# A change to a kernel

A Trainium2 kernel in raw Bass. Each change is traced through the code before it is run; then its result is given, and at the end why.

## The inputs

The reference program's inputs, by name, type and shape:

~~~text
x: float32 [8, 512, 512]
ctx_512: float32 [8, 64, 128]
L0_xattn_Wq: float32 [512, 512]
L0_xattn_Wkv_expand: float32 [1024, 128]
L0_xattn_Wout: float32 [512, 512]
L0_ffn_router_w: float32 [8, 512]
L0_ffn_wg: float32 [8, 512, 256]
L0_ffn_wu: float32 [8, 512, 256]
L0_ffn_wd: float32 [8, 256, 512]
L0_ffn_sg_w: float32 [512, 256]
L0_ffn_sg_b: float32 [256]
L0_ffn_su_w: float32 [512, 256]
L0_ffn_su_b: float32 [256]
L0_ffn_sd_w: float32 [256, 512]
L0_ffn_sd_b: float32 [512]
~~~

## The kernel

This version passes the check below. Parts that the changes do not touch are left out, as marked.

~~~python
import concourse.bass as bass
from concourse import mybir
from contextlib import ExitStack
F32 = mybir.dt.float32
F16 = mybir.dt.float16
I32 = mybir.dt.int32
U32 = mybir.dt.uint32
ALU = mybir.AluOpType
ACT = mybir.ActivationFunctionType
AX = mybir.AxisListType
P = 128
B, S, H = 8, 512, 512
NH, HD = 16, 32
SK, L = 64, 128
E, I = 8, 256
C = H // P
CI = I // P
PAIRS = NH // 2
HPC = P // HD
TPB = S // P
T = B * S // P
TOKENS = T * P
SLOTS = 2 * T + E - 1
VW = HD + 1
ROW = H + E
Y_RING = 4
ADD_BEHIND = 6
LAG = 6
ROUTE_AT = 10
HOT_AT = ROUTE_AT + 7
# ... lines 31 to 36 stand in the diff
GU = C * 2 * I
WE = GU + CI * H
PIECE = 512
PIECES = WE // PIECE
W_UP = 2.0 ** 14
X_UP = 2.0 ** 11
# ... lines 43 to 45 left out
XW = 1.0 / (X_UP * W_UP)
M_CTX, M_WK, M_WV, M_WQ, M_WO, M_GU, M_DOWN, M_BIAS, M_R = range(9)
N_MAG = 9
MAGS = N_MAG - M_WO
(S_K, S_V, S_EXP, S_X1, S_GU, S_HID, S_BASE, S_R, S_TMP, S_TMP2) = range(10)
N_SC = 10
def xattn_moe(nc, x, ctxT, wqT, wkT, wvT, woT, routerT, experts, shared, sh_b, sd_b, out):
    xn_dram = nc.dram_tensor("normed_tokens", [TOKENS, ROW], F32, kind="Internal").ap()
# ... lines 54 to 56 left out
    with stack:
        def sb(name, shape, dt=F32):
            return stack.enter_context(nc.sbuf_tensor(name, shape, dt))
        def sem(name):
            return stack.enter_context(nc.semaphore(name))
# ... lines 62 to 70 left out
        ctx_sb, wk_sb, wv_sb, wq_raw, wo_raw, sh_raw, r_raw = staged
        ctx_sb = ctx_sb.rearrange("p (b d k) -> p b d k", b=B, d=2)
        w_sh = sb("w_sh", [P, 2, WE], F16)
        w_q = sb("w_q", [P, 2, C * H], F16)
        w_o = sb("w_o", [P, 2, C * H], F16)
        w_r = sb("w_r", [P, 2, C * E], F16)
        sizes = (C * B * SK, B * PAIRS * HD, C * HPC * SK, PAIRS * 2 * VW)
        kv_store = sb("kv_store", [P, sum(sizes)])[:, :]
        k_all, v_all, k_bd, v_bd = [kv_store[:, sum(sizes[:n]):sum(sizes[:n + 1])].bitcast(F16) for n in range(4)]
        k_all = k_all.rearrange("p (v c k) -> p v c k", v=2, c=C)
        v_all = v_all.rearrange("p (v b r d) -> p v b r d", v=2, b=B, r=PAIRS)
        k_bd = k_bd.rearrange("p (v c h k) -> p v c h k", v=2, c=C, h=HPC)
        v_bd = v_bd.rearrange("p (v r h w) -> p v r h w", v=2, r=PAIRS, h=2)
        bd_flat = kv_store[:, sum(sizes[:2]):]
# ... lines 85 to 91 stand in the diff
        mag_max = sb("mag_max", [MAGS, 2])
        mag_diag = sb("mag_diag", [MAGS, 2, MAGS])
        ones_rows = sb("ones_rows", [MAGS, P])
        pow2 = sb("pow2", [P, N_MAG])
        inv2 = sb("inv2", [P, N_MAG])
        sc = sb("sc", [P, N_SC])
        emag = sb("emag", [P, 3])
        emax = sb("emax", [P, 3])
        epow = sb("epow", [P, E, 2])
        einv = sb("einv", [P, E, 2])
        esc = sb("esc", [P, E, 2])
        x_in = sb("x_in", [P, 4, ROW])
        xn1 = sb("xn1", [P, H])
        xn1T = sb("xn1T", [P, 2, C, P], F16)
        qT = sb("qT", [P, 2, C, P], F16)
        probs = sb("probs", [P, NH, SK])
        probsT = sb("probsT", [P, 2, PAIRS, P], F16)
        attn = sb("attn", [P, NH, HD])
        attnT = sb("attnT", [P, 2, C, P], F16)
        xy = sb("xy", [P, 2, H])
        x1, base = xy[:, 0, :], xy[:, 1, :]
        xn2 = sb("xn2", [P, 2, ROW])
        xn2T = sb("xn2T", [P, 2, C, P], F16)
# ... lines 115 to 121 stand in the diff
        stats = sb("stats", [P, 2, 6])
        moments = sb("moments", [P, 2, 2])
        rstd = sb("rstd", [P, 2, 3])
        recip = sb("recip", [P, NH])
        head_max = sb("head_max", [P, NH])
        logits = sb("logits", [P, T, E])
        TE = T * E
# ... lines 129 to 132 left out
        te = dict(t=T, e=E)
# ... lines 134 to 164 left out
        GATE_BANK, UP_BANK, DOWN_BANK, XG_BANK, RANK_BANK, HOT_BANK = (5, 7), (2, 3), (0, 1), (4, 6), 4, 6
# ... lines 166 to 169 left out
        y_w_terms = sb("y_w_terms", [P, E])
        psum = stack.enter_context(nc.psum_tensor("psum", [P, 8, 512], F32))
        def bank(n, k=1):
            return psum[:, n:n + k, :].rearrange("p n w -> p (n w)")
        def flat(t4):
            return t4.rearrange("p c q -> p (c q)")
        waits_met = sem("waits_met")
        ctx_in, wq_in, wo_in, wsh_in, bias_in = [sem(n) for n in ("ctx_in", "wq_in", "wo_in", "wsh_in", "bias_in")]
# ... lines 178 to 185 stand in the diff
            sem(n) for n in ("expert_in", "e_mags", "e_mags_stored", "e_mags_back", "e_chain", "e_scales_ready",
                             "piece_hi", "piece_split")]
        xa_loaded = [sem(f"xa_loaded{i}") for i in range(2)]
        xr_loaded = [sem(f"xr_loaded{i}") for i in range(2)]
        ln_chain = [sem("ln1_chain"), sem("ln2_chain")]
        ln_var = [sem("ln1_var"), sem("ln2_var")]
        ln_eps = [sem("ln1_eps"), sem("ln2_eps")]
        ln_pow = [sem("ln1_pow"), sem("ln2_pow")]
# ... lines 194 to 201 stand in the diff
            "attnT_mm", "attnT_hi", "attnT_ready", "proj_mm", "x1_ready", "x1b_ready")]
        xn2_ready, xn2T_mm, xn2T_hi, xn2T_ready, xT_stored, router_mm, logits_ready, logits_stored, base_stored = [
            sem(n) for n in ("xn2_ready", "xn2T_mm", "xn2T_hi", "xn2T_ready", "xT_stored", "router_mm",
                             "logits_ready", "logits_stored", "base_stored")]
        xn2_stored = [sem(f"xn2_stored{i}") for i in range(2)]
        route_const, route_chain, both_ready, rank_mm = [sem(n) for n in (
            "route_const", "route_chain", "both_ready", "rank_mm")]
        hot_ready, hot_used = sem("hot_ready"), sem("hot_used")
        gather_ready, add_ready, experts_ready, tables_ready = [sem(n) for n in (
            "gather_ready", "add_ready", "experts_ready", "tables_ready")]
        adds_ready, add_turn = sem("adds_ready"), sem("add_turn")
        y_added = [sem(f"y_added{i}") for i in range(2)]
        gathered = [sem(f"gathered{i}") for i in range(4)]
        shared_in = [sem(f"shared_in{i}") for i in range(4)]
        base_back = [sem(f"base_back{i}") for i in range(Y_RING)]
        y_stored = [sem(f"y_stored{i}") for i in range(Y_RING)]
# ... lines 218 to 223 stand in the diff
            return not isinstance(tile, int) or 0 <= tile < T
        def wait(eng, semaphore, value):
            if not isinstance(value, int) or value > 0:
                eng.wait_ge(semaphore, value)
        def plain(eng):
            eng.sem_inc(waits_met, 1)
# ... lines 230 to 268 left out
        def _(sp):
            def load_x(tile, j):
                wait(sp, xn1_ready, tile - 1)
                sp.dma_start(x_in[:, j % 2, 0:H], x[bass.ds(tile * P, P), :]).then_inc(xa_loaded[j % 2], 16)
            def load_again(tile, j):
                wait(sp, x1_ready, tile - 1)
                sp.dma_start(x_in[:, 2 + j % 2, 0:H], x[bass.ds(tile * P, P), :]).then_inc(xr_loaded[j % 2], 16)
            def load_expert(e):
                sp.dma_start(exp_raw[:, bass.ds(e * WE, WE)],
                             experts[:, bass.ds(e, 1), :].rearrange("p o w -> p (o w)")).then_inc(expert_in, 16)
            def through_dram(e):
                here = mag_dram[bass.ds(e * P * 3, P * 3)]
# ... lines 281 to 284 left out
            def step(b, j):
                tile = TPB * b + j
                t3, t5, t6 = tile - 3, tile - 5, tile - 6
                if live(tile + 1) and not (isinstance(b, int) and (b, j) == (0, 0)):
                    load_x(tile + 1, j + 1)
                if live(t3):
                    load_again(t3, j + 1)
# ... lines 292 to 305 stand in the diff
                if j == 0 and e is not None:
                    sp.wait_ge(expert_in, 16 * e)
                    load_expert(e)
                if live(t5):
# ... lines 310 to 315 stand in the diff
                if j == 3 and found(b) is not None:
                    through_dram(b)
            def load_shared(n):
                if n >= 4:
                    sp.wait_ge(up_mm, n - 3)
                else:
                    sp.wait_ge((q_mm, scores_mm, av_mm, av_mm)[n], T)
# ... lines 323 to 347 left out
            sp.dma_start(wo_raw, woT).then_inc(wo_in, 16)
            sp.dma_start(r_raw, routerT).then_inc(wsh_in, 16)
            sp.dma_start(sh_raw, shared).then_inc(wsh_in, 16)
# ... lines 351 to 376 left out
            def turn_hid(t):
                sp.wait_ge(parts_ready, t + 1)
                wait(sp, down_mm, T + t - 3)
                sp.dma_start_transpose(hidT[:, t % 4, :, :, :].rearrange("p v c q -> p (v c) q"),
                                       hid_parts[:, t % 2, :, :].rearrange("p v i -> p (v i)")
# ... lines 382 to 388 left out
                    turn_hid(t)
                if t >= 4:
                    pass_turn(t - 1)
# ... lines 392 to 408 stand in the diff
            def inv_std(which, tile):
                pool.wait_ge(ln_var[which], tile + 1)
                wait(pool, (xn1_ready, xn2_ready)[which], tile)
                plain(pool)
                pool.tensor_scalar(rstd[:, which, 0:1], moments[:, which, 1:2], EPS, None, ALU.add).then_inc(ln_eps[which], 1)
                pool.wait_ge(ln_eps[which], tile + 1)
                pool.tensor_tensor(rstd[:, which, 1:2], rstd[:, which, 0:1], minus_half[:, :],
                                   ALU.pow).then_inc(ln_pow[which], 1)
                pool.wait_ge(ln_pow[which], tile + 1)
                plain(pool)
                pool.tensor_scalar(rstd[:, which, 2:3], moments[:, which, 0:1], -1.0, rstd[:, which, 1:2],
                                   ALU.mult, ALU.mult).then_inc(ln_rstd[which], 1)
            def low_piece(e, k):
                pool.wait_ge(piece_hi, 2 * (e * PIECES + k + 1))
# ... lines 423 to 428 stand in the diff
                    plain(pool)
                    pool.tensor_copy(k_bd[rows, :, :, h, :], k_all[rows, :, :, bass.ds(b * SK, SK)]).then_inc(k_bd_ready, 1)
                    pool.wait_ge(k_bd_ready, HPC * b + h + 1)
            def batch_values(b):
                for h in range(2):
                    rows = slice(SK * h, SK * h + SK)
                    plain(pool)
                    pool.tensor_copy(v_bd[rows, :, :, h, 0:HD],
                                     v_all[rows, :, bass.ds(b, 1), :, :].rearrange("p v o r d -> p v (o r) d")
                                     ).then_inc(v_bd_ready, 1)
# ... lines 439 to 445 stand in the diff
                if j == 3 and live(t3):
                    wait(pool, av_mm, t3)
                    if isinstance(t3, int) and t3 == 0:
# ... lines 449 to 454 stand in the diff
                    wait(pool, scores_mm, t2 + 1)
# ... lines 456 to 461 stand in the diff
                if live(t4):
                    inv_std(1, t4)
                    pool.wait_ge(x1_ready, t4 + 1)
                    wait(pool, base_stored, 16 * t4)
                    if isinstance(t4, int) and t4 == 0:
                        pool.wait_ge(bias_in, 32)
# ... lines 468 to 473 stand in the diff
            with pool.Fori(2, B) as b:
                for j in range(TPB):
                    step(b, j)
# ... lines 477 to 484 left out
            pool.affine_select(out=tri, in_=tri, compare_op=ALU.is_ge, fill=0.0, base=-1,
# ... lines 486 to 500 left out
            pool.wait_ge(logits_stored, 16 * T)
            def gather(t):
                wait(pool, y_w_ready, t - 3)
# ... lines 504 to 506 left out
            def add(t):
                pool.wait_ge(y_ready, T + t + 1)
                wait(pool, y_added[t % 2], 16 * (t // 2))
                if t in (1, 2):
                    pool.wait_ge(y_added[(t - 1) % 2], 16 * ((t + 1) // 2))
                wait(pool, add_turn, t - 2)
# ... lines 513 to 527 left out
        def _(act):
            def copy(dst, src, scale, done):
                act.activation(dst, src, ACT.Copy, scale=scale).then_inc(done, 1)
            def first_weights():
                act.wait_ge(scales_ready, 1)
                act.wait_ge(k_mm, 1)
                copy(k_all[:, 0, :, :].rearrange("p c k -> p (c k)"), bank(0, 4), sc[:, S_K:S_K + 1], k_hi)
                copy(w_q[:, 0, :], wq_raw, sc[:, S_TMP:S_TMP + 1], wq_hi)
                for b in (0, 4):
                    act.wait_ge(v_mm, b + 4)
                    for h in range(2):
                        copy(*value_parts(0, b, h), sc[SK * h:SK * h + SK, S_V:S_V + 1], v_hi)
            def more_weights():
# ... lines 541 to 550 stand in the diff
                act.wait_ge(e_scales_ready, e + 1)
                wait(act, piece_split, e * PIECES + k)
                plain(act)
                copy(split_piece(e, 0, k), raw_piece(e, k), esc_now, piece_hi)
                copy(piece[:, :], raw_piece(e, k), esc_now, piece_hi)
            def step(b, j):
# ... lines 557 to 565 stand in the diff
                    act.activation(xn2[:, (j + 1) % 2, 0:H], x1, ACT.Identity, bias=rstd[:, 1, 2:3],
                                   scale=rstd[:, 1, 1:2]).then_inc(xn2_ready, 1)
# ... lines 568 to 573 stand in the diff
                if live(t3):
                    for n in range(2):
                        act.wait_ge(probsT_mm, 2 * t3 + n + 1)
                        copy(probsT_flat[:, 4 * P * n:4 * P * n + 4 * P], bank(n), P_UP, probsT_hi)
                if live(t5):
                    act.wait_ge(xn2T_mm, t5 + 1)
                    wait(act, xT_stored, 16 * t5)
                    copy(flat(xn2T[:, 0, :, :]), bank(6), X_UP, xn2T_hi)
# ... lines 582 to 589 stand in the diff
                                   scale=rstd[:, 0, 1:2]).then_inc(xn1_ready, 1)
                if pieces:
                    high_piece(e, pieces[0])
                entry_amid(tile, entry)
                if live(t2):
                    act.wait_ge(shifted, t2 + 1)
                    act.activation(probs[:, :, :], probs[:, :, :], ACT.Exp, scale=sc[:, S_EXP:S_EXP + 1]).then_inc(probs_ready, 1)
                if len(pieces) > 1:
                    high_piece(e, pieces[1])
                if isinstance(b, int) and (b, j) == (0, 0):
                    first_weights()
            def entry(n):
# ... lines 602 to 611 left out
                if elive(m):
                    wait(act, hid_ready, m)
                    if tm is None:
# ... lines 615 to 620 left out
                        wait(act, down_mm, m - 1)
# ... lines 622 to 630 left out
        def _(dve):
# ... lines 632 to 636 left out
            def magnitude(col, src):
                dve.tensor_reduce(mags[:, col:col + 1], src, AX.X, ALU.max, apply_absolute_value=True).then_inc(mags_ready, 1)
# ... lines 639 to 650 left out
            def col(table, n):
                return table[:, n:n + 1]
            def low(dst, src, scale, high, done):
                dve.scalar_tensor_tensor(dst, src, scale, high, ALU.mult, ALU.subtract).then_inc(done, 1)
            def first_weights():
# ... lines 656 to 667 left out
                dve.tensor_scalar(col(sc, S_EXP), col(sc, S_EXP), col(pow2, M_WQ), None, ALU.mult).then_inc(scales_ready, 1)
# ... lines 669 to 671 left out
                for n, b in enumerate((0, 4)):
                    for h in range(2):
                        dve.wait_ge(v_hi, 2 * n + h + 1)
                        dst, src = value_parts(1, b, h)
                        low(dst, src, sc[SK * h:SK * h + SK, S_V:S_V + 1], value_parts(0, b, h)[0], v_split)
                    if n == 0:
                        dve.wait_ge(wq_hi, 1)
                        low(w_q[:, 1, :], wq_raw, col(sc, S_TMP), w_q[:, 0, :], wq_split)
            def more_scales():
# ... lines 681 to 692 left out
                link(dve.tensor_scalar(col(sc, S_GU), col(pow2, M_GU), XW, None, ALU.mult))
                link(dve.tensor_scalar(col(sc, S_R), col(pow2, M_R), XW, None, ALU.mult))
                link(dve.tensor_scalar(col(sc, S_TMP2), col(pow2, M_BIAS), 2.0, None, ALU.mult))
                link(dve.scalar_tensor_tensor(col(sc, S_TMP2), col(pow2, M_GU), 2.0 ** 10, col(sc, S_TMP2),
                                              ALU.mult, ALU.add))
                g, inv_g = col(sc, S_BASE), col(sc, S_HID)
                link(dve.tensor_scalar(g.bitcast(I32), col(sc, S_TMP2).bitcast(I32), 0x7F800000, None, ALU.bitwise_and))
                link(dve.tensor_scalar(inv_g.bitcast(I32), g.bitcast(I32), -1.0, float(0x7F000000), ALU.mult, ALU.add))
                link(dve.tensor_scalar(inv_g, inv_g, inv_g, 2.0 ** 13, ALU.mult, ALU.mult))
                link(dve.tensor_scalar(inv_g, inv_g, col(sc, S_GU), None, ALU.mult))
                link(dve.tensor_scalar(sh_bias[:, CI:2 * CI], sh_bias[:, CI:2 * CI], col(inv2, M_GU), X_UP * W_UP,
                                       ALU.mult, ALU.mult))
# ... lines 705 to 722 stand in the diff
            def expert_magnitudes(e, n):
                if n == 0:
                    dve.wait_ge(expert_in, 16 * (e + 1))
                    wait(dve, e_mags_stored, 16 * e)
                start, size = ((0, GU // 2), (GU // 2, GU // 2), (GU, WE - GU))[n]
                plain(dve)
                dve.tensor_reduce(emag[:, n:n + 1], exp_raw[:, bass.ds(e * WE + start, size)], AX.X, ALU.max,
                                  apply_absolute_value=True).then_inc(e_mags, 1)
            def expert_scales(e):
                steps = [0]
                def after(ins):
                    steps[0] += 1
                    ins.then_inc(e_chain, 1)
                    dve.wait_ge(e_chain, 5 * e + steps[0])
                dve.wait_ge(e_mags_back, 16 * (e + 1))
# ... lines 738 to 744 stand in the diff
                after(dve.tensor_scalar(i2.bitcast(I32), p2.bitcast(I32), -1.0, float(0x7F000000), ALU.mult, ALU.add))
                dve.tensor_scalar(esc[:, bass.ds(e, 1), :].rearrange("p o n -> p (o n)"), i2, W_UP, None, ALU.mult
# ... lines 747 to 764 stand in the diff
                                      ALU.subtract).then_inc(attnT_ready, 1)
                if live(t3):
                    for n in range(2):
# ... lines 768 to 776 stand in the diff
                entry_amid(tile, entry)
                if live(t2):
# ... lines 779 to 789 stand in the diff
                                      ALU.subtract).then_inc(shifted, 1)
                if live(t4):
                    dve.wait_ge(proj_mm, t4 + 1)
                    dve.wait_ge(xr_loaded[j % 2], 16 * (TPB // 2 * b + j // 2 - 1))
                    wait(dve, x1b_ready, t4)
                    wait(dve, xn2_ready, t4)
                    dve.scalar_tensor_tensor(x1, bank(4), col(sc, S_X1), x_in[:, 2 + j % 2, 0:H], ALU.mult,
                                             ALU.add).then_inc(x1_ready, 1)
                    dve.wait_ge(x1_ready, t4 + 1)
                    stage_stats(1, x1, t4)
                if live(t3):
# ... lines 801 to 806 stand in the diff
                                      recip[:, :].rearrange("p (n q) -> p n q", n=2)[:, :, :, None].to_broadcast(
                                          [P, 2, NH // 2, HD]), ALU.mult).then_inc(attn_ready, 1)
                if j == 0 and found(b - 1) is not None:
                    expert_scales(b - 1)
                if isinstance(b, int) and (b, j) == (0, 0):
# ... lines 812 to 819 stand in the diff
                ins.then_inc(route_chain, 1)
                dve.wait_ge(route_chain, route_links[0])
            def by_te(a):
# ... lines 823 to 825 left out
            def over_e(a):
                return a[:, :, None].to_broadcast([P, T, E])
            def over_slots(a):
                return a[:, None, :].to_broadcast([P, SLOTS, E])
# ... lines 830 to 840 left out
            def route_first():
                dve.wait_ge(logits_ready, T)
# ... lines 843 to 877 left out
            def route_hot(quad):
                if quad == 0:
                    dve.wait_ge(xT_stored, 16 * T)
                wait(dve, hot_used, quad - 1)
# ... lines 882 to 951 left out
            def entry(n):
# ... lines 953 to 961 left out
                if tm is not None:
# ... lines 963 to 965 left out
                    wait(dve, y_w_ready, tm)
# ... lines 967 to 971 left out
                if elive(m):
                    dve.wait_ge(silu_ready, m + 1)
                    dve.wait_ge(up_mm, m + 1)
                    if tm is None:
                        wait(dve, hidT_ready, m)
                        up = psum[:, UP_BANK[m % 2], 0:I]
                        for o in range(CI):
                            here = slice(o * P, (o + 1) * P)
                            ins = dve.scalar_tensor_tensor(hid[:, here], up[:, here], sh_bias[:, CI + o:CI + o + 1],
# ... lines 981 to 984 left out
                    else:
                        if tm == 0:
                            dve.wait_ge(hidT_ready, m)
                        wait(dve, parts_ready, tm)
# ... lines 989 to 1006 left out
            dve.wait_ge(const_ready, 2)
            over_tiles(dve, step, entry)
        @block.tensor
        def _(pe):
            def transposes(dst, src, n, done):
                for c in range(n):
                    last = pe.transpose(dst[:, c * P:(c + 1) * P], src[:, c * P:(c + 1) * P], ident[:, :])
                last.then_inc(done, 1)
            PASSES = ((0, 0), (0, 1), (1, 0))
            def product(dst, lhsT, rhs, n, done=None):
                for c in range(n):
                    for a, z in PASSES:
                        last = pe.matmul(dst, lhsT(a, c), rhs(z, c), start=(c == 0 and a == z == 0),
                                         stop=(c == n - 1 and a == 1))
                if done is not None:
                    last.then_inc(done, 1)
            def chunks(t4):
                return lambda v, c: t4[:, v, c, :]
            def columns(w, width, first=0):
                return lambda v, c: w[:, v, first + c * width:first + (c + 1) * width]
            def spread_magnitudes(a, z):
                n = z - a
                pe.wait_ge(mags_ready, z)
                pe.transpose(psum[0:n, 6, 0:P], mags[:, a:z], ident[:, :]).then_inc(mags_turned, 1)
# ... lines 1031 to 1036 left out
            def first_products():
                pe.wait_ge(ctx_in, 4 * 16)
                for c in range(C):
                    last = pe.matmul(psum[:, c, :].rearrange("p (b k) -> p b k", b=B), wk_sb[:, c * P:(c + 1) * P],
                                     ctx_sb[:, :, 0, :], start=True, stop=True)
                last.then_inc(k_mm, 1)
                spread_magnitudes(0, M_WO)
                pe.wait_ge(scales_ready, 1)
                for b in range(4):
                    values(b)
                pe.wait_ge(k_split, 1)
# ... lines 1048 to 1054 stand in the diff
                        for a, z in PASSES:
                            last = pe.matmul(dst[:, o * P:(o + 1) * P], weights(a, c, o), xT[:, z, c, :],
                                             start=(c == 0 and a == z == 0), stop=(c == C - 1 and a == 1))
# ... lines 1058 to 1070 stand in the diff
                    pe.wait_ge(attn_ready, t4 + 1)
                    wait(pe, x1_ready, t4)
                    transposes(bank(4), attn_flat, C, attnT_mm)
                if live(t3):
                    pe.wait_ge(probs_ready, t3 + 1)
                    wait(pe, attn_ready, t3)
                    for n in range(2):
# ... lines 1078 to 1084 stand in the diff
                    wait(pe, xn1T_ready, t1)
                    transposes(bank(7), xn1[:, :], C, xn1T_mm)
                entry_amid(tile, entry)
                if live(t2):
                    pe.wait_ge(qT_ready, t2 + 1)
# ... lines 1090 to 1107 stand in the diff
                    if j == 3:
                        pe.wait_ge(v_bd_ready, 2 * (b + 1))
                    for r in range(PAIRS):
                        dst = psum[:, r // 4, (r % 4) * 2 * VW:(r % 4 + 1) * 2 * VW]
                        for a, z in PASSES:
# ... lines 1113 to 1123 stand in the diff
                pe.wait_ge(both_ready, 1)
                pe.wait_ge(route_const, 3)
                pe.wait_ge(x1_ready, T)
                pe.matmul(psum[:, RANK_BANK, 0:TE], tri, both, start=True, stop=True)
                pe.matmul(psum[:, RANK_BANK, TE:2 * TE], ones_pp, both, start=True, stop=True).then_inc(rank_mm, 1)
            def hot(quad):
                half, n = quad // (QUADS // 2), quad % 2
                pe.wait_ge(hot_ready, 16 * (quad + 1))
                for k in range(2):
                    for i in range(4):
                        last = pe.matmul(psum[:, HOT_BANK, half * SLOTS:(half + 1) * SLOTS], hot_lo[:, n, k, i, :],
                                         hot_hi[n][:, k, i, :], start=(quad % (QUADS // 2) == k == i == 0),
                                         stop=(quad % (QUADS // 2) == QUADS // 2 - 1 and (k, i) == (1, 3)))
                last.then_inc(hot_used, 1)
# ... lines 1138 to 1142 left out
            def entry(n):
# ... lines 1144 to 1149 left out
                if t is not None:
                    pe.wait_ge(gathered[t % 4], 16 * (t // 4 + 1))
                    wait(pe, xgT_ready, t - 1)
                    transposes(bank(XG_BANK[t % 2]), x_in[:, t % 4, :], C, xg_mm)
                if elive(m):
# ... lines 1155 to 1161 stand in the diff
                        turned(bank(UP_BANK[m % 2]), xgT[m % 4],
                               lambda v, c, o: w_sh[:, v, c * 2 * I + I + o * P:c * 2 * I + I + (o + 1) * P], CI, up_mm)
                    else:
                        pe.wait_ge(xgT_ready, tm + 1)
                        e = expert_now[tm % 4]
                        product(bank(GU_BANK[m % 2]), chunks(xgT[m % 4]),
                                lambda v, c: expert_part(e, v, c * 2 * I, 2 * I), C, up_mm)
                k = down_at(n)
                if k is not None:
# ... lines 1171 to 1175 left out
                    wait(pe, y_ready, k - 1)
# ... lines 1177 to 1184 left out
                if t is not None:
                    if t == 0:
                        pe.wait_ge(experts_ready, 1)
                        pe.wait_ge(piece_split, E * PIECES)
# ... lines 1189 to 1222 left out
~~~

## The check

Each version is built for the chip and then run in the instruction-level simulator with its race detector on. The run must end, and the outputs must be finite and agree with the reference within bounds. A version can fail by a data race, a semaphore race, a deadlock, NaN or inf, wrong values, a read of memory that it has not written, or a refusal by the build. The simulator fills memory that was never written with NaN and refuses most reads of bytes that still belong to an earlier tile.

## Change 1, to the kernel above

~~~diff
--- before.py
+++ after.py
@@ -31,6 +31,7 @@
 ENTRIES = T + SLOTS
 EPS = 1e-5
 BIG = 3.4e38
+MASKED = -3.0e38
 FAR = 8192.0
 TINY = 2.0 ** -50
 SCALE = float(HD) ** -0.5
@@ -85,7 +86,8 @@
         ident = sb("ident", [P, P])
         sh_bias = sb("sh_bias", [P, 4])
         sd_bias = sb("sd_bias", [P, H])
-        mask = sb("mask", [P, SK])
+        ident16 = sb("ident16", [P, P], mybir.dt.bfloat16)
+        too_late = sb("too_late", [P, SK], mybir.dt.bfloat16)
         minus_half = sb("minus_half", [P, 1])
         mags = sb("mags", [P, N_MAG])
         maxima = sb("maxima", [P, N_MAG])
@@ -115,7 +117,8 @@
         silu_g = sb("silu_g", [P, I])
         hid = sb("hid", [P, I])
         hidT = sb("hidT", [P, 4, 2, CI, P], F16)
-        hid_parts = sb("hid_parts", [P, 2, 2, I], F16)
+        xn2T_f = sb("xn2T_f", [P, H])
+        hid_parts = xn2T_f[:, :].bitcast(F16).rearrange("p (r v i) -> p r v i", r=2, v=2)
         tabs = sb("tabs", [P, 4 * SLOTS])
         piece = sb("piece", [P, PIECE])
         mag_rows = sb("mag_rows", [P, P * 3])
@@ -178,8 +181,7 @@
         const_made, const_ready, kv_zeroed = sem("const_made"), sem("const_ready"), sem("kv_zeroed")
         mags_ready, mags_turned, diag_ready, mags_spread, scale_chain, scales_ready = [sem(n) for n in (
             "mags_ready", "mags_turned", "diag_ready", "mags_spread", "scale_chain", "scales_ready")]
-        wq_hi, wq_split, wo_hi, wo_split, wsh_hi, wsh_split = [sem(n) for n in (
-            "wq_hi", "wq_split", "wo_hi", "wo_split", "wsh_hi", "wsh_split")]
+        wq_hi, wq_split, wo_split, wsh_split = [sem(n) for n in ("wq_hi", "wq_split", "wo_split", "wsh_split")]
         k_mm, k_hi, k_split, v_mm, v_hi, v_split, k_bd_ready, v_bd_ready = [sem(n) for n in (
             "k_mm", "k_hi", "k_split", "v_mm", "v_hi", "v_split", "k_bd_ready", "v_bd_ready")]
         expert_in, e_mags, e_mags_stored, e_mags_back, e_chain, e_scales_ready, piece_hi, piece_split = [
@@ -194,8 +196,7 @@
         ln_rstd = [sem("ln1_rstd"), sem("ln2_rstd")]
         xn1_ready, xn1T_mm, xn1T_hi, xn1T_ready, q_mm, qT_hi, qT_ready = [sem(n) for n in (
             "xn1_ready", "xn1T_mm", "xn1T_hi", "xn1T_ready", "q_mm", "qT_hi", "qT_ready")]
-        scores_mm, masked, max_ready, shifted, probs_ready = [sem(n) for n in (
-            "scores_mm", "masked", "max_ready", "shifted", "probs_ready")]
+        scores_mm, max_ready, shifted, probs_ready = [sem(n) for n in ("scores_mm", "max_ready", "shifted", "probs_ready")]
         probsT_mm, probsT_hi, probsT_ready, av_mm, recip_ready, attn_ready = [sem(n) for n in (
             "probsT_mm", "probsT_hi", "probsT_ready", "av_mm", "recip_ready", "attn_ready")]
         attnT_mm, attnT_hi, attnT_ready, proj_mm, x1_ready, x1b_ready = [sem(n) for n in (
@@ -218,6 +219,8 @@
         xg_mm, xgT_hi, xgT_ready, gate_mm, up_mm, silu_ready, hid_ready, hidT_hi, hidT_ready = [
             sem(n) for n in ("xg_mm", "xgT_hi", "xgT_ready", "gate_mm", "up_mm", "silu_ready", "hid_ready", "hidT_hi", "hidT_ready")]
         parts_hi, parts_ready, hid_turned = sem("parts_hi"), sem("parts_ready"), [sem(f"hid_turned{i}") for i in range(4)]
+        wo_scaled, wsh_scaled = sem("wo_scaled"), sem("wsh_scaled")
+        hot_at_ready = sem("hot_at_ready")
         down_mm, y_w_made, y_w_ready, y_ready = [sem(n) for n in (
             "down_mm", "y_w_made", "y_w_ready", "y_ready")]
         def live(tile):
@@ -292,14 +295,10 @@
                 if live(t5):
                     sp.wait_ge(x1b_ready, t5 + 1)
                     sp.dma_start(out[bass.ds(t5 * P, P), :], base).then_inc(base_stored, 16)
-                if live(t6):
-                    sp.wait_ge(logits_ready, t6 + 1)
-                    sp.dma_start(xn_dram[bass.ds(t6 * P, P), H:ROW],
-                                 logits[:, bass.ds(t6, 1), :].rearrange("p o e -> p (o e)")).then_inc(logits_stored, 16)
                 e = found(b + 1)
                 if j == 0 and isinstance(b, int) and b == 2:
-                    sp.wait_ge(wsh_split, 3)
-                    sp.wait_ge(wo_split, 1)
+                    sp.wait_ge(wsh_split, 7)
+                    sp.wait_ge(wo_split, 4)
                     sp.wait_ge(wq_split, 1)
                     sp.wait_ge(k_split, 1)
                     sp.wait_ge(v_split, 4)
@@ -310,6 +309,11 @@
                     sp.wait_ge(xn2_ready, t5 + 1)
                     sp.dma_start(xn_dram[bass.ds(t5 * P, P), 0:H], xn2[:, (j + 1) % 2, 0:H]
                                  ).then_inc(xn2_stored[(j + 1) % 2], 16)
+                if live(t6):
+                    sp.wait_ge(logits_ready, t6 + 1)
+                    sp.dma_start(xn_dram[bass.ds(t6 * P, P), H:ROW],
+                                 logits[:, bass.ds(t6, 1), :].rearrange("p o e -> p (o e)")).then_inc(logits_stored, 16)
+                if live(t5):
                     sp.wait_ge(xn2T_ready, t5 + 1)
                     sp.dma_start(xT_dram[bass.ds(t5 * P, P), :], xn2T[:, :, :, :].rearrange("p v c q -> p (v c q)")
                                  ).then_inc(xT_stored, 16)
@@ -392,17 +396,19 @@
         @block.gpsimd
         def _(pool):
             pool.memset(ident[:, :], 0.0).then_inc(const_made, 1)
-            pool.memset(mask[:, :], BIG).then_inc(const_made, 1)
+            pool.memset(too_late[:, :], 0.0).then_inc(const_made, 1)
             pool.memset(minus_half[:, :], -0.5).then_inc(const_made, 1)
             pool.wait_ge(const_made, 3)
             pool.affine_select(out=ident[:, :], in_=ident[:, :], compare_op=ALU.not_equal, fill=1.0, base=0,
                                pattern=[[-1, P]], channel_multiplier=1).then_inc(const_ready, 1)
-            pool.affine_select(out=mask[:, :], in_=mask[:, :], compare_op=ALU.is_ge, fill=-BIG, base=0,
+            pool.wait_ge(const_ready, 1)
+            pool.tensor_copy(ident16[:, :], ident[:, :]).then_inc(const_ready, 1)
+            pool.affine_select(out=too_late[:, :], in_=too_late[:, :], compare_op=ALU.is_ge, fill=MASKED, base=0,
                                pattern=[[-1, SK]], channel_multiplier=1).then_inc(const_ready, 1)
             pool.memset(ones_rows[:, :], 1.0).then_inc(const_ready, 1)
             pool.memset(bd_flat, 0.0).then_inc(kv_zeroed, 1)
             pool.wait_ge(kv_zeroed, 1)
-            pool.wait_ge(const_ready, 3)
+            pool.wait_ge(const_ready, 4)
             for h in range(2):
                 pool.memset(v_bd[SK * h:SK * h + SK, 0, :, h, HD:VW], 1.0).then_inc(kv_zeroed, 1)
             pool.wait_ge(kv_zeroed, 3)
@@ -423,6 +429,20 @@
                 plain(pool)
                 pool.tensor_tensor(split_piece(e, 1, k), piece[:, :], split_piece(e, 0, k),
                                    ALU.subtract).then_inc(piece_split, 1)
+            def low_weights(dst, scaled, start, size, done):
+                pool.tensor_tensor(dst[:, 1, start:start + size], scaled[:, start:start + size],
+                                   dst[:, 0, start:start + size], ALU.subtract).then_inc(done, 1)
+            def more_weights(tile):
+                if tile in (2, 3):
+                    pool.wait_ge(wo_scaled, 2)
+                    for k in range(2 * tile - 4, 2 * tile - 2):
+                        low_weights(w_o, wo_raw, k * PIECE, PIECE, wo_split)
+                if tile == 4:
+                    pool.wait_ge(wsh_scaled, 6)
+                    low_weights(w_r, r_raw, 0, C * E, wsh_split)
+                if tile in (5, 6, 7):
+                    for k in range(2 * tile - 10, 2 * tile - 8):
+                        low_weights(w_sh, sh_raw, k * PIECE, PIECE, wsh_split)
             def batch_keys(b):
                 for h in range(HPC):
                     rows = slice(HD * h, HD * h + HD)
@@ -439,7 +459,7 @@
                     pool.wait_ge(v_bd_ready, 2 * b + h + 1)
             def step(b, j):
                 tile = TPB * b + j
-                t2, t3, t4 = [tile - n for n in range(2, 5)]
+                t2, t3, t4, t5 = [tile - n for n in range(2, 6)]
                 e, pieces = pieces_at(b, j)
                 if live(tile):
                     inv_std(0, tile)
@@ -449,6 +469,13 @@
                         pool.wait_ge(v_split, 4)
                     pool.wait_ge(ln_rstd[0], tile + 1)
                     batch_values(b)
+                if live(t5):
+                    pool.wait_ge(xn2T_hi, 2 * (t5 + 1))
+                    if j == 3:
+                        wait(pool, v_bd_ready, 2 * (b + 1) if live(t3) else 0)
+                    plain(pool)
+                    pool.tensor_tensor(flat(xn2T[:, 1, :, :]), xn2T_f[:, :], flat(xn2T[:, 0, :, :]),
+                                       ALU.subtract).then_inc(xn2T_ready, 1)
                 if pieces:
                     low_piece(e, pieces[0])
                 if j == 1 and live(t2 + 1):
@@ -456,6 +483,8 @@
                     if isinstance(b, int) and b == 0:
                         pool.wait_ge(k_split, 1)
                     pool.wait_ge(ln_rstd[0], tile + 1)
+                    if live(t5):
+                        pool.wait_ge(xn2T_ready, t5 + 1)
                     if pieces:
                         pool.wait_ge(piece_split, e * PIECES + pieces[0] + 1)
                     batch_keys(b)
@@ -468,6 +497,8 @@
                     pool.tensor_tensor(base, x1, sd_bias[:, :], ALU.add).then_inc(x1b_ready, 1)
                 if len(pieces) > 1:
                     low_piece(e, pieces[1])
+                if isinstance(tile, int):
+                    more_weights(tile)
             for b in range(2):
                 for j in range(TPB):
                     step(b, j)
@@ -541,10 +572,15 @@
                 act.wait_ge(wo_in, 16)
                 act.wait_ge(wsh_in, 32)
                 act.wait_ge(scales_ready, 2)
-                copy(w_o[:, 0, :], wo_raw, inv2[:, M_WO:M_WO + 1], wo_hi)
-                copy(w_sh[:, 0, 0:GU], sh_raw[:, 0:GU], inv2[:, M_GU:M_GU + 1], wsh_hi)
-                copy(w_sh[:, 0, GU:WE], sh_raw[:, GU:WE], inv2[:, M_DOWN:M_DOWN + 1], wsh_hi)
-                copy(w_r[:, 0, :], r_raw, inv2[:, M_R:M_R + 1], wsh_hi)
+                copy(w_o[:, 0, :], wo_raw, inv2[:, M_WO:M_WO + 1], wo_scaled)
+                copy(wo_raw, wo_raw, inv2[:, M_WO:M_WO + 1], wo_scaled)
+            def shared_weights():
+                copy(w_r[:, 0, :], r_raw, inv2[:, M_R:M_R + 1], wsh_scaled)
+                copy(r_raw, r_raw, inv2[:, M_R:M_R + 1], wsh_scaled)
+                copy(w_sh[:, 0, 0:GU], sh_raw[:, 0:GU], inv2[:, M_GU:M_GU + 1], wsh_scaled)
+                copy(sh_raw[:, 0:GU], sh_raw[:, 0:GU], inv2[:, M_GU:M_GU + 1], wsh_scaled)
+                copy(w_sh[:, 0, GU:WE], sh_raw[:, GU:WE], inv2[:, M_DOWN:M_DOWN + 1], wsh_scaled)
+                copy(sh_raw[:, GU:WE], sh_raw[:, GU:WE], inv2[:, M_DOWN:M_DOWN + 1], wsh_scaled)
             def high_piece(e, k):
                 which = 0 if k < GU // PIECE else 1
                 esc_now = esc[:, bass.ds(e, 1), which]
@@ -557,9 +593,6 @@
                 tile = TPB * b + j
                 t1, t2, t3, t4, t5, t6 = [tile - n for n in range(1, 7)]
                 e, pieces = pieces_at(b, j)
-                if live(t6):
-                    act.wait_ge(router_mm, t6 + 1)
-                    copy(logits[:, bass.ds(t6, 1), :], psum[:, 6, 0:E], sc[:, S_R:S_R + 1], logits_ready)
                 if live(t5):
                     act.wait_ge(ln_rstd[1], t5 + 1)
                     wait(act, xn2_stored[(j + 1) % 2], 16 * (TPB // 2 * b + (j - 5) // 2))
@@ -568,6 +601,9 @@
                 if live(t2):
                     act.wait_ge(q_mm, t2 + 1)
                     copy(flat(qT[:, 0, :, :]), bank(5), Q_DOWN, qT_hi)
+                if live(t6):
+                    act.wait_ge(router_mm, t6 + 1)
+                    copy(logits[:, bass.ds(t6, 1), :], psum[:, 2, 0:E], sc[:, S_R:S_R + 1], logits_ready)
                 if live(t4):
                     act.wait_ge(attnT_mm, t4 + 1)
                     copy(flat(attnT[:, 0, :, :]), bank(4), 1.0, attnT_hi)
@@ -582,8 +618,13 @@
                 if live(t1):
                     act.wait_ge(xn1T_mm, t1 + 1)
                     copy(flat(xn1T[:, 0, :, :]), bank(7), X_UP, xn1T_hi)
+                if live(t5):
+                    wait(act, xn2T_ready, t5)
+                    copy(xn2T_f[:, :], bank(6), X_UP, xn2T_hi)
                 if isinstance(b, int) and (b, j) == (0, 2):
                     more_weights()
+                if isinstance(b, int) and (b, j) == (0, 3):
+                    shared_weights()
                 if live(tile):
                     act.wait_ge(ln_rstd[0], tile + 1)
                     act.activation(xn1[:, :], x_in[:, j % 2, 0:H], ACT.Identity, bias=rstd[:, 0, 2:3],
@@ -705,18 +746,10 @@
                 link(dve.tensor_scalar(g, g, g, 2.0 ** -13 / W_UP, ALU.mult, ALU.mult))
                 link(dve.tensor_scalar(g, g, col(pow2, M_DOWN), None, ALU.mult))
                 dve.tensor_scalar(inv2[:, M_WO:N_MAG], inv2[:, M_WO:N_MAG], W_UP, None, ALU.mult).then_inc(scales_ready, 1)
-            def more_weights():
-                dve.wait_ge(scales_ready, 2)
-                dve.wait_ge(wo_hi, 1)
-                low(w_o[:, 1, :], wo_raw, col(inv2, M_WO), w_o[:, 0, :], wo_split)
-            def shared_weights():
-                dve.wait_ge(wsh_hi, 3)
-                low(w_sh[:, 1, 0:GU], sh_raw[:, 0:GU], col(inv2, M_GU), w_sh[:, 0, 0:GU], wsh_split)
-                low(w_sh[:, 1, GU:WE], sh_raw[:, GU:WE], col(inv2, M_DOWN), w_sh[:, 0, GU:WE], wsh_split)
-                low(w_r[:, 1, :], r_raw, col(inv2, M_R), w_r[:, 0, :], wsh_split)
             def stage_stats(which, src, tile):
                 wait(dve, ln_rstd[which], tile)
                 dve.bn_stats(stats[:, which, :], src).then_inc(ln_chain[which], 1)
+            def join_stats(which, tile):
                 dve.wait_ge(ln_chain[which], tile + 1)
                 plain(dve)
                 dve.bn_aggr(moments[:, which, :], stats[:, which, :]).then_inc(ln_var[which], 1)
@@ -738,7 +771,7 @@
                 plain(dve)
                 after(dve.tensor_reduce(emax[:, :], mag_rows[:, 0:3 * P].rearrange("p (q n) -> p n q", q=P), AX.X, ALU.max))
                 after(dve.tensor_scalar(emax[:, 1:3], emax[:, 1:3], TINY, None, ALU.max))
-                after(dve.tensor_tensor(emax[:, 1:2], emax[:, 0:1], emax[:, 1:2], ALU.max))
+                after(dve.tensor_scalar(emax[:, 1:2], emax[:, 1:2], emax[:, 0:1], None, ALU.max))
                 p2 = epow[:, bass.ds(e, 1), :].rearrange("p o n -> p (o n)")
                 i2 = einv[:, bass.ds(e, 1), :].rearrange("p o n -> p (o n)")
                 after(dve.tensor_scalar(p2.bitcast(I32), emax[:, 1:3].bitcast(I32), 0x7F800000, None, ALU.bitwise_and))
@@ -747,18 +780,18 @@
                                   ).then_inc(e_scales_ready, 1)
             def step(b, j):
                 tile = TPB * b + j
-                t1, t2, t3, t4, t5 = [tile - n for n in range(1, 6)]
+                t1, t2, t3, t4 = [tile - n for n in range(1, 5)]
                 e = found(b)
                 if live(tile):
                     dve.wait_ge(xa_loaded[j % 2], 16 * (TPB // 2 * b + j // 2 + 1))
                     stage_stats(0, x_in[:, j % 2, 0:H], tile)
                 if e is not None and j in ((1, 2, 3) if isinstance(b, int) and b == 0 else (0, 2, 3)):
                     expert_magnitudes(e, max(0, j - 1))
+                if live(tile):
+                    join_stats(0, tile)
                 if live(t2):
                     dve.wait_ge(qT_hi, t2 + 1)
                     low(flat(qT[:, 1, :, :]), bank(5), Q_DOWN, flat(qT[:, 0, :, :]), qT_ready)
-                if isinstance(b, int) and (b, j) == (0, 2):
-                    more_weights()
                 if live(t4):
                     dve.wait_ge(attnT_hi, t4 + 1)
                     dve.tensor_tensor(flat(attnT[:, 1, :, :]), bank(4), flat(attnT[:, 0, :, :]),
@@ -768,9 +801,6 @@
                         dve.wait_ge(probsT_hi, 2 * t3 + n + 1)
                         low(probsT_flat[:, 8 * P + 4 * P * n:8 * P + 4 * P * n + 4 * P], bank(n), P_UP,
                             probsT_flat[:, 4 * P * n:4 * P * n + 4 * P], probsT_ready)
-                if live(t5):
-                    dve.wait_ge(xn2T_hi, t5 + 1)
-                    low(flat(xn2T[:, 1, :, :]), bank(6), X_UP, flat(xn2T[:, 0, :, :]), xn2T_ready)
                 if live(t1):
                     dve.wait_ge(xn1T_hi, t1 + 1)
                     low(flat(xn1T[:, 1, :, :]), bank(7), X_UP, flat(xn1T[:, 0, :, :]), xn1T_ready)
@@ -779,11 +809,6 @@
                     dve.wait_ge(scores_mm, t2 + 1)
                     wait(dve, probsT_mm, 2 * t2)
                     scores = bank(2, 2).rearrange("p (h k) -> p h k", k=SK)
-                    if j == 2:
-                        dve.tensor_tensor(probs[:, :, :], scores, mask[:, None, :].to_broadcast([P, NH, SK]),
-                                          ALU.min).then_inc(masked, 1)
-                        dve.wait_ge(masked, b + 1)
-                        scores = probs[:, :, :]
                     dve.tensor_reduce(head_max[:, :], scores, AX.X, ALU.max).then_inc(max_ready, 1)
                     dve.wait_ge(max_ready, t2 + 1)
                     dve.tensor_tensor(probs[:, :, :], scores, head_max[:, :, None].to_broadcast([P, NH, SK]),
@@ -801,6 +826,9 @@
                     dve.wait_ge(av_mm, t3 + 1)
                     av = psum[:, 0:2, 0:4 * 2 * VW].rearrange("p n (q w) -> p n q w", w=VW)
                     dve.reciprocal(recip[:, :].rearrange("p (n q) -> p n q", n=2), av[:, :, :, HD]).then_inc(recip_ready, 1)
+                if live(t4):
+                    join_stats(1, t4)
+                if live(t3):
                     dve.wait_ge(recip_ready, t3 + 1)
                     wait(dve, attnT_mm, t3)
                     dve.tensor_tensor(attn[:, :, :].rearrange("p (n q) d -> p n q d", n=2), av[:, :, :, 0:HD],
@@ -812,8 +840,6 @@
                     first_weights()
                 if isinstance(b, int) and (b, j) == (0, 1):
                     more_scales()
-                if isinstance(b, int) and (b, j) == (0, 2):
-                    shared_weights()
             route_links = [0]
             def then(ins):
                 route_links[0] += 1
@@ -1048,7 +1074,7 @@
                 for b in range(4, B):
                     values(b)
                 pe.wait_ge(v_split, 2)
-            pe.wait_ge(const_ready, 3)
+            pe.wait_ge(const_ready, 4)
             def turned(dst, xT, weights, n, done):
                 for o in range(n):
                     for c in range(C):
@@ -1058,13 +1084,19 @@
                 last.then_inc(done, 1)
             def step(b, j):
                 tile = TPB * b + j
-                t1, t2, t3, t4, t5 = [tile - n for n in range(1, 6)]
+                t1, t2, t3, t4, t5, t6 = [tile - n for n in range(1, 7)]
                 if live(t2):
                     pe.wait_ge(xn1T_ready, t2 + 1)
                     wait(pe, qT_ready, t2)
                     if isinstance(t2, int) and t2 == 0:
                         pe.wait_ge(wq_split, 1)
                     turned(bank(5), xn1T, lambda v, c, o: w_q[:, v, c * H + o * P:c * H + (o + 1) * P], C, q_mm)
+                if live(t6):
+                    pe.wait_ge(xn2T_ready, t6 + 1)
+                    wait(pe, shifted, t3 + 1 if live(t3) else T)
+                    if isinstance(t6, int) and t6 == 0:
+                        pe.wait_ge(wsh_split, 1)
+                    product(psum[:, 2, 0:E], chunks(xn2T), columns(w_r, E), C, router_mm)
                 if isinstance(b, int) and (b, j) == (0, 2):
                     spread_magnitudes(M_WO, N_MAG)
                 if live(t4):
@@ -1078,7 +1110,7 @@
                         transposes(bank(n), probs_flat[:, 4 * P * n:4 * P * n + 4 * P], PAIRS // 2, probsT_mm)
                 if live(t5):
                     pe.wait_ge(xn2_ready, t5 + 1)
-                    wait(pe, logits_ready, t5)
+                    wait(pe, xn2T_ready, t5)
                     transposes(bank(6), xn2[:, (j + 1) % 2, :], C, xn2T_mm)
                 if live(t1):
                     pe.wait_ge(xn1_ready, t1 + 1)
@@ -1090,18 +1122,22 @@
                     if isinstance(t2, int) and t2 == 0:
                         pe.wait_ge(v_split, 4)
                     wait(pe, shifted, t2)
+                    wait(pe, logits_ready, t6 + 1 if live(t6) else 0)
                     if j == 2:
                         pe.wait_ge(k_bd_ready, HPC * (b + 1))
                     for c in range(C):
                         dst = psum[:, 2 + c // 2, (c % 2) * 2 * P:(c % 2) * 2 * P + 2 * P]
                         for a, z in PASSES:
                             last = pe.matmul(dst, qT[:, a, c, :], k_bd[:, z, c, :, :].rearrange("p h k -> p (h k)"),
-                                             start=(a == z == 0), stop=(a == 1))
+                                             start=(a == z == 0), stop=(a == 1 and j != 2))
+                        if j == 2:
+                            last = pe.matmul(dst.rearrange("p (h k) -> p h k", k=SK), ident16[:, :],
+                                             too_late[:, None, :].to_broadcast([P, HPC, SK]), start=False, stop=True)
                     last.then_inc(scores_mm, 1)
                 if live(t4):
                     pe.wait_ge(attnT_ready, t4 + 1)
                     if isinstance(t4, int) and t4 == 0:
-                        pe.wait_ge(wo_split, 1)
+                        pe.wait_ge(wo_split, 4)
                     product(bank(4), chunks(attnT), columns(w_o, H), C, proj_mm)
                 if live(t3):
                     pe.wait_ge(probsT_ready, 2 * (t3 + 1))
@@ -1113,11 +1149,6 @@
                             last = pe.matmul(dst, probsT[:, a, r, :], v_bd[:, z, r, :, :].rearrange("p h w -> p (h w)"),
                                              start=(a == z == 0), stop=(a == 1))
                     last.then_inc(av_mm, 1)
-                if live(t5):
-                    pe.wait_ge(xn2T_ready, t5 + 1)
-                    if isinstance(t5, int) and t5 == 0:
-                        pe.wait_ge(wsh_split, 3)
-                    product(psum[:, 6, 0:E], chunks(xn2T), columns(w_r, E), C, router_mm)
                 if isinstance(b, int) and (b, j) == (0, 0):
                     first_products()
             def rank():
@@ -1155,7 +1186,7 @@
                     wait(pe, hid_ready, m - 1)
                     if tm is None:
                         if m == 0:
-                            pe.wait_ge(wsh_split, 3)
+                            pe.wait_ge(wsh_split, 7)
                         pe.wait_ge(shared_in[m % 4], 16 * (m // 4 + 1))
                         turned(bank(GATE_BANK[m % 2]), xgT[m % 4],
                                lambda v, c, o: w_sh[:, v, c * 2 * I + o * P:c * 2 * I + (o + 1) * P], CI, gate_mm)
~~~

### Trace

1. The hunks in order.
- `MASKED = -3.0e38` is added.
- `mask` is replaced by `ident16` and `too_late`, both bf16.
- `hid_parts` becomes an fp16 view of the new `xn2T_f`.
- Semaphores `wo_hi`, `wsh_hi`, `masked` go; `wo_scaled`, `wsh_scaled`, `hot_at_ready` come.
- SP: the logits store moves below the `xn2` store, and the staging waits become `wsh_split` 7 and `wo_split` 4.
- Pool: new constants, low parts of `w_o`, `w_r`, `w_sh`, and the low part of `xn2T`.
- ACT: in-place scaled copies of the raw weights, the logits copy moved and reading bank 2, a second copy into `xn2T_f`.
- DVE: weight splits, mask and `xn2T` low removed; statistics split into `stage_stats` and `join_stats`; one `emax` step becomes `tensor_scalar`.
- PE: `const_ready` 4, the router moved to the top at t6 in bank 2, the mask as a fifth kind of matmul, new waits.

2. Constants. Pool's `const_ready` increments are the `ident` select (1), the `ident16` copy (2), the `too_late` select (3) and `ones_rows` (4). The copy follows `pool.wait_ge(const_ready, 1)`. DVE still waits for 2, which covers `ident`; it no longer reads a mask. PE waits for 4, covering both new operands. SBUF grows by 256 + 128 - 256 = 128 bytes, and `xn2T_f` at 2048 bytes equals the old `hid_parts`.

3. Mask matmul. At j = 2, t2 = 4b is the batch's first tile. `ident16.T @ too_late` gives row p, key k the value `too_late[p, k]`: 0 for p >= k, else about -3.0e38. Row 0 keeps key 0, so every head maximum is a real score. The products 0 * -3.0e38 are zero, and score plus -3.0e38 is finite. `start=False` adds onto columns set by the `start` matmul of the same 256-column region, `stop` moves to the mask matmul, and `scores_mm` hangs on the last one. PSUM bits: each c starts its group after the former c's group in that bank has ended, so a cleared bit harms nothing. DVE then reads one PSUM and one SBUF operand. This closes.

4. Weight splits. ACT does `copy(w_o[:, 0, :], wo_raw, ...)` and then scales `wo_raw` in place. The second write follows the first read on one engine in program order, with no wait between them. Pool waits `wo_scaled` 2 and does pieces 0,1 at tile 2 and 2,3 at tile 3: 4 in all, 2048 columns. `wsh_split` counts `w_r` at tile 4, then six pieces at tiles 5 to 7: 7, and 6 * 512 = 3072 = WE. PE needs `wo_split` 4 at tile 4 and `wsh_split` 1 at tile 6, with `w_r` first. SP waits at tile 8. No cycle appears: ACT's copies need `scales_ready` 2, from DVE step 1 and PE step 2, and neither waits on Pool's pieces.

5. `xn2T`. ACT increments `xn2T_hi` twice a tile; Pool waits `2 * (t5 + 1)` before reading `xn2T_f` and the high half. ACT's next `xn2T_f` write waits `xn2T_ready` t5. PE's next transpose into bank 6 waits the same, so both ACT reads of bank 6 are over. Does ACT overwrite `xn2T` under the router? In step tile, the router of t6 precedes the transposes of t5 on PE, matmuls complete in program order, and ACT waits `xn2T_mm` t5 + 1; also `router_mm` t6 + 1 was met. `xT_stored` 16 * t5 protects the store. `hid_parts` is used only by expert entries, which need routing and so all logits. Closed.

6. Statistics and Pool order. `bn_aggr` now comes after `expert_magnitudes`; it still waits `ln_chain`, and `expert_in` comes from an earlier SP step. Pool at j = 3 waits `v_bd_ready` 2(b + 1), just incremented by its own `batch_values`; at b = 8 the value is 0. `xn2T_hi` on ACT precedes `xn1`, and its inputs do not need Pool's later work of the same step. No deadlock.

7. Bank 2 in steady state. Question: can the router meet the scores? At tile 12, router t6 = 6 waits `shifted` >= 10, which is the DVE's last read of scores for tile 9. ACT copies `psum[:, 2, 0:E]` and increments `logits_ready`; PE waits for 7 before the scores of tile 10. Both directions hold.

8. Bank 2 in the tail. T = 32, so router tiles 26 to 31 run at steps 32 to 37. From step 34 on t2 is dead, so the `logits_ready` wait inside `if live(t2)` is gone. Bank 2 has another user: `UP_BANK` is (2, 3), written by the entries, and `entry_amid(tile, entry)` stands inside the step. The lines of `entry_amid` and `over_tiles` are left out, so the first tile with an entry is not printed. The printed facts point to the tail: `load_shared` waits `q_mm`, `scores_mm`, `av_mm` at T one by one, which are met at steps 33, 33 and 34, and a call inside the step has a purpose only if entries fall within the steps.

9. Given an entry m = 0 at some step s from 34 to 37, are its accesses ordered with the router? PE's printed waits there are `hid_ready` m - 1, `wsh_split` 7 and `shared_in`, then gate into bank 5 and up into bank 2. ACT's copy of logits t6 from bank 2 in step s has no wait from PE's up matmul; PE meets only `xn2_ready`, which ACT raises before that copy, and `attn_ready`, `x1_ready`, `probs_ready`, `xn2T_ready` from earlier work. `shared_in` orders it only if SP had already passed the matching `logits_ready`, which lies in left-out lines.

10. The other direction, step s + 1 up to 37: router t6 writes bank 2 with `start` after `xn2T_ready` t6 + 1 and `shifted` T. DVE reads up of entry 0 from `psum[:, UP_BANK[0], 0:I]` only after ACT's `silu_ready`. Among PE's waits between the two are `attnT_ready` and `probsT_ready`, both raised by DVE before its own `entry_amid`; Pool's `xn2T_ready` rests on ACT's copy, ahead of ACT's `entry_amid`. No printed line makes the router wait for that entry's `hid_ready`. Under the old code the router sat in bank 6, outside gate, up and down banks. The Trainium skill says two engines on one bank and quadrant at once raise a collision, so disjoint columns would not help either.

11. Weighing. Masks, splits, `xn2T` and counts all close. The remaining fault is bank 2 between the router or its ACT read and the up products of shared entries started inside the drain. It depends on unprinted placement, but the per-tile conditions printed make an overlap the likelier reading. The forecast is a data race on PSUM bank 2, with a pass still possible if the hidden placement keeps entries behind the last logits.

Verdict before the run: it fails with a data race (chance of passing: 45 in 100).

### Result

The version failed with a data race.

~~~text
PsumBankConflict: PSUM bank conflict (core 0): PE WRITE(psum) and the earlier Activation READ(psum) both use PSUM bank 2, partitions 0-31, and nothing orders them: the earlier instruction is Activation instruction #439 and engine PE is only synchronized with Activation instructions through #438.
Prior Instruction I-3637 : ACT Activation wait:S[router_mm]>=29 out=[dt.float32@logits_set+224:[[256, 128], [1, 8]]] in=[dt.float32@psum_set+1024:[[4096, 128], [1, 8]], 0, dt.float32@sc_set+7:[[10, 128], [1, 1]], 0] func=ActivationFunctionType.Copy  update:S[logits_ready]++1
Current Instruction I-8703 :  PE Matmult out=[dt.float32@psum_set+1024:[[4096, 128], [1, 128]]] in=[dt.float16@xn1T_set:[[1024, 128], [1, 128]], dt.float16@w_sh_set+256:[[6144, 128], [1, 128]]] start_tensor_calc=True stop_tensor_calc=False tile_size=(128, 128) tile_position=(0, 0) 
~~~

## Trying a fix

Steps 8 to 10 found it. I-3637 waits `router_mm` 29, so t6 = 28 in step 34; I-8703 is entry 0's up product, `w_sh` offset 256. The dead-t2 drain needs another router bank: bank 6, free after `xn2T_ready`, with `logits_ready` guarding the next transposes.

~~~diff
--- before.py
+++ after.py
@@ -604,5 +604,5 @@
                 if live(t6):
                     act.wait_ge(router_mm, t6 + 1)
-                    copy(logits[:, bass.ds(t6, 1), :], psum[:, 2, 0:E], sc[:, S_R:S_R + 1], logits_ready)
+                    copy(logits[:, bass.ds(t6, 1), :], psum[:, 2 if live(t2) else 6, 0:E], sc[:, S_R:S_R + 1], logits_ready)
                 if live(t4):
                     act.wait_ge(attnT_mm, t4 + 1)
@@ -1097,5 +1097,5 @@
                     if isinstance(t6, int) and t6 == 0:
                         pe.wait_ge(wsh_split, 1)
-                    product(psum[:, 2, 0:E], chunks(xn2T), columns(w_r, E), C, router_mm)
+                    product(psum[:, 2 if live(t2) else 6, 0:E], chunks(xn2T), columns(w_r, E), C, router_mm)
                 if isinstance(b, int) and (b, j) == (0, 2):
                     spread_magnitudes(M_WO, N_MAG)
@@ -1112,4 +1112,5 @@
                     pe.wait_ge(xn2_ready, t5 + 1)
                     wait(pe, xn2T_ready, t5)
+                    wait(pe, logits_ready, 0 if live(t2) else t5)
                     transposes(bank(6), xn2[:, (j + 1) % 2, :], C, xn2T_mm)
                 if live(t1):
~~~

Steps 34 to 37 leave bank 2 to the entries. Router t6 enters bank 6 after `xn2T_ready` t6 + 1, hence after both ACT reads; the next transposes wait for t6 + 1 = t5 logits. ACT's logits copy needs only `q_mm` and `router_mm`, both earlier on PE, so no cycle appears. Later hot and gather products follow all logits. The main risk is a fault further on in the left-out expert phase, such as the shared `hid_parts` bytes. Chance of passing: 84 in 100.

The patched version passed the check.

The run confirms that the named conflict is gone and nothing further fails; the patched version was not run on a chip. It cures the fault and keeps the router early, giving up bank 2 in steps 34 to 37 and some overlap there: the transposes wait for the logits copy. "needs only `q_mm` and `router_mm`" is false: there `q_mm` is not waited, while `ln_rstd[1]` and `xn2_stored` precede the copy. "entry 0's" is likely; the lines show an even m. That no entry starts before step 34, where the patch first changes the bank, rests on left-out lines; only the passed check bears it out.

## Why change 1 failed

The Trainium skill's PSUM page gives the rule: two engines must not touch one bank and quadrant at the same time. Before change 1 the router product and the logits copy used bank 6, outside `UP_BANK`, and the next transposes into it waited `logits_ready` t5.

A chip would be harmed if the two overlap: a TensorE write against a ScalarE read raises `PSUM_COLLISION`, even on disjoint columns, and the read mostly gets wrong data. That overlap was not run. The two accesses in the message also share the first eight columns of the bank, so an up product that writes them before the copy reads them replaces the logits even without an access at the same moment.

The trace in hindsight. Step 9 decided it: PE "meets only `xn2_ready`, which ACT raises before that copy". Step 8 rightly found the score guard gone from step 34.

One slip, in step 1: "the mask as a fifth kind of matmul". `PASSES` has three entries, so the mask is the fourth matmul for each c.

Steps 8 to 10 rested on left-out lines for where an entry starts; the message settles that a shared up product is not ordered after the logits copy. The opposite direction in step 10, the router writing before DVE has read up, was not reported by the run. In the patched version it cannot arise, because its router no longer uses bank 2 once t2 is dead.

To carry over. When a PSUM result is moved to another bank, list every user of that bank, including work that starts during the pipeline's drain, and check which guards sit inside a liveness condition that is already false there.
